# Expert-combine tail of a fused cross-attention and MoE kernel: per-chunk arrival semaphores for the gathered expert outputs, and one SBUF buffer shared between DRAM zeroing and that gather

A Trainium2 kernel in raw Bass, reviewed for correctness before it was run.

## The reference

~~~python
import numpy as np
import jax
import jax.numpy as jnp
def _softmax(x, axis=-1):
    return jax.nn.softmax(x, axis=axis)
def _gelu(x):
    return jax.nn.gelu(x, approximate=True)
def _silu(x):
    return jax.nn.silu(x)
def _sigmoid(x):
    return jax.nn.sigmoid(x)
def _layernorm(x, axis=-1, eps=1e-05):
    m = jnp.mean(x, axis=axis, keepdims=True)
    v = jnp.var(x, axis=axis, keepdims=True)
    return (x - m) / jnp.sqrt(v + eps)
def _scatter_add(tgt, idx, src, axis=0):
    return tgt.at[idx].add(src)
def _segment_sum(src, seg, n):
    return jax.ops.segment_sum(src, seg, n)
kernel_name = 'mk_xattn_ffn_d1_seqx_r8_f7d8eb'
def setup_inputs(seed: int=0):
    np.random.seed(seed)
    _w = jnp.asarray
    def _rec_inputs():
        import jax
        import jax.numpy as jnp
        _rk = jax.random.key(seed)
        x = 4.136e-05 + 0.9999 * jax.random.normal(jax.random.fold_in(_rk, 1), (32, 56, 128), jnp.float32)
        _lenS = 56 - jax.random.randint(jax.random.fold_in(_rk, 7), (32,), 0, max(1, 56 // 4) + 1, jnp.int32)
        _lenS2 = 1500 - jax.random.randint(jax.random.fold_in(_rk, 8), (32,), 0, max(1, 1500 // 4) + 1, jnp.int32)
        _ctx_1024P = jax.random.normal(jax.random.fold_in(_rk, 11), (32, 16, 128), jnp.float32)
        _ctx_1024c = jax.random.dirichlet(jax.random.fold_in(_rk, 511), 0.3 * jnp.ones((16,), jnp.float32), (32, 1500))
        _ctx_1024t = jnp.einsum('bsk,bkd->bsd', _ctx_1024c, _ctx_1024P)
        _ctx_1024t = _ctx_1024t * jax.lax.rsqrt(jnp.mean(jnp.square(_ctx_1024t)) + 1e-12) * 0.953939
        ctx_1024 = 7.22013e-05 + 1.00017 * (_ctx_1024t + 0.3 * jax.random.normal(jax.random.fold_in(_rk, 611), (32, 1500, 128), jnp.float32))
        _validS = jnp.arange(56)[None, :] < _lenS[:, None]
        _validS2 = jnp.arange(1500)[None, :] < _lenS2[:, None]
        _causal = jnp.tril(jnp.ones((56, 56), dtype=bool))
        mask_BxSxS2_bf1 = jnp.ones((32, 56, 1500), dtype=bool)
        return (x, ctx_1024, mask_BxSxS2_bf1)
    x, ctx_1024, mask_BxSxS2_bf1 = _rec_inputs()
    def _L0_xattn_setup():
        import jax, jax.numpy as jnp
        import numpy as np
        B, T, C, H = (4, 256, 128, 16)
        HD = C // H
        key = jax.random.key(seed)
        ks = jax.random.split(key, 8)
        s = 0.02
        return {'k': jax.random.normal(ks[0], (B, T, C), jnp.float32), 'q': jax.random.normal(ks[1], (B, T, C), jnp.float32), 'v': jax.random.normal(ks[2], (B, T, C), jnp.float32), 'mask': jnp.ones((B, T, T), dtype=bool), 'Wk': jax.random.normal(ks[3], (C, C), jnp.float32) * s, 'bk': jnp.zeros((C,), jnp.float32), 'Wq': jax.random.normal(ks[4], (C, C), jnp.float32) * s, 'bq': jnp.zeros((C,), jnp.float32), 'Wv': jax.random.normal(ks[5], (C, C), jnp.float32) * s, 'bv': jnp.zeros((C,), jnp.float32), 'Wo': jax.random.normal(ks[6], (C, C), jnp.float32) * s, 'bo': jnp.zeros((C,), jnp.float32)}
    _L0_xattn_all = _L0_xattn_setup()
    _L0_xattn_in = {k: v for k, v in _L0_xattn_all.items() if k in ('Wk', 'bk', 'Wq', 'bq', 'Wv', 'bv', 'Wo', 'bo')}
    del _L0_xattn_all
    def _L0_ffn_setup():
        import jax, jax.numpy as jnp
        import numpy as np
        D_MODEL = 128
        FF = 512
        E = 8
        TOP_K = 2
        CAP_FACTOR = 1.25
        B, T = (4, 256)
        def _moe_forward(x, gate_w, gate_b, w1, b1, w2, b2):
            Bb, Tt, d = x.shape
            S = Bb * Tt
            C = int(CAP_FACTOR * S / E)
            xf = x.reshape(S, d)
            logits = xf @ gate_w + gate_b
            probs = jax.nn.softmax(logits, axis=1)
            topk_p, topk_i = jax.lax.top_k(probs, TOP_K)
            topk_pn = topk_p / jnp.sum(topk_p, axis=1, keepdims=True)
            rows = jnp.arange(S)
            w_te = jnp.zeros((S, E), xf.dtype).at[rows[:, None], topk_i].set(topk_pn)
            mask = jnp.zeros((S, E), bool).at[rows[:, None], topk_i].set(True)
            rank = jnp.cumsum(mask.astype(jnp.int32), axis=0)
            slot = jnp.where(mask & (rank <= C), rank - 1, C)
            e_grid = jnp.broadcast_to(jnp.arange(E), (S, E))
            t_grid = jnp.broadcast_to(rows[:, None], (S, E))
            buf = jnp.full((E, C + 1), S, jnp.int32).at[e_grid, slot].set(t_grid)
            idx = buf[:, :C]
            valid = idx < S
            x_pad = jnp.concatenate([xf, jnp.zeros((1, d), xf.dtype)], axis=0)
            xin = x_pad[idx]
            h = jax.nn.relu(jnp.einsum('ecd,edh->ech', xin, w1) + b1[:, None, :])
            out = jnp.einsum('ech,ehd->ecd', h, w2) + b2[:, None, :]
            w_pad = jnp.concatenate([w_te, jnp.zeros((1, E), xf.dtype)], axis=0)
            tok_w = w_pad[idx, jnp.arange(E)[:, None]]
            out = out * jnp.where(valid, tok_w, 0.0)[:, :, None]
            final = jnp.zeros((S + 1, d), xf.dtype).at[idx.reshape(-1)].add(out.reshape(-1, d))[:S]
            return final.reshape(Bb, Tt, d)
        key = jax.random.key(seed)
        ks = jax.random.split(key, 7)
        s = 0.02
        return {'x': jax.random.normal(ks[0], (B, T, D_MODEL), jnp.float32), 'gate_w': jax.random.normal(ks[1], (D_MODEL, E), jnp.float32) * s, 'gate_b': jnp.zeros((E,), jnp.float32), 'w1': jax.random.normal(ks[2], (E, D_MODEL, FF), jnp.float32) * s, 'b1': jnp.zeros((E, FF), jnp.float32), 'w2': jax.random.normal(ks[3], (E, FF, D_MODEL), jnp.float32) * s, 'b2': jnp.zeros((E, D_MODEL), jnp.float32)}
    _L0_ffn_all = _L0_ffn_setup()
    _L0_ffn_in = {k: v for k, v in _L0_ffn_all.items() if k in ('gate_w', 'gate_b', 'w1', 'b1', 'w2', 'b2')}
    del _L0_ffn_all
    return {'x': x, 'ctx_1024': ctx_1024, 'mask_BxSxS2_bf1': mask_BxSxS2_bf1, 'L0_xattn_Wk': _L0_xattn_in['Wk'], 'L0_xattn_bk': _L0_xattn_in['bk'], 'L0_xattn_Wq': _L0_xattn_in['Wq'], 'L0_xattn_bq': _L0_xattn_in['bq'], 'L0_xattn_Wv': _L0_xattn_in['Wv'], 'L0_xattn_bv': _L0_xattn_in['bv'], 'L0_xattn_Wo': _L0_xattn_in['Wo'], 'L0_xattn_bo': _L0_xattn_in['bo'], 'L0_ffn_gate_w': _L0_ffn_in['gate_w'], 'L0_ffn_gate_b': _L0_ffn_in['gate_b'], 'L0_ffn_w1': _L0_ffn_in['w1'], 'L0_ffn_b1': _L0_ffn_in['b1'], 'L0_ffn_w2': _L0_ffn_in['w2'], 'L0_ffn_b2': _L0_ffn_in['b2']}
def reference(x, ctx_1024, mask_BxSxS2_bf1, L0_xattn_Wk, L0_xattn_bk, L0_xattn_Wq, L0_xattn_bq, L0_xattn_Wv, L0_xattn_bv, L0_xattn_Wo, L0_xattn_bo, L0_ffn_gate_w, L0_ffn_gate_b, L0_ffn_w1, L0_ffn_b1, L0_ffn_w2, L0_ffn_b2):
    import jax
    import jax.numpy as jnp
    def _L0_xattn_ref(k, q, v, mask, Wk, bk, Wq, bq, Wv, bv, Wo, bo):
        import jax, jax.numpy as jnp
        import numpy as np
        B, T, C, H = (4, 256, 128, 16)
        HD = C // H
        Bn, Tk, Cn = k.shape
        Tq = q.shape[1]
        hd = Cn // H
        kp = (k @ Wk + bk).reshape(Bn, Tk, H, hd).transpose(0, 2, 1, 3)
        qp = (q @ Wq + bq).reshape(Bn, Tq, H, hd).transpose(0, 2, 1, 3)
        vp = (v @ Wv + bv).reshape(Bn, Tk, H, hd).transpose(0, 2, 1, 3)
        att = jnp.einsum('bhqd,bhkd->bhqk', qp, kp) * (1.0 / jnp.sqrt(jnp.float32(hd)))
        causal = jnp.tril(jnp.ones((Tq, Tk), dtype=bool))
        m = causal[None, None, :, :] & mask[:, None, :, :]
        att = jnp.where(m, att, jnp.float32(-1000000000.0))
        att = jax.nn.softmax(att, axis=-1)
        y = jnp.einsum('bhqk,bhkd->bhqd', att, vp)
        y = y.transpose(0, 2, 1, 3).reshape(Bn, Tq, Cn)
        return y @ Wo + bo
    def _L0_ffn_ref(x, gate_w, gate_b, w1, b1, w2, b2):
        import jax, jax.numpy as jnp
        import numpy as np
        D_MODEL = 128
        FF = 512
        E = 8
        TOP_K = 2
        CAP_FACTOR = 1.25
        B, T = (4, 256)
        def _moe_forward(x, gate_w, gate_b, w1, b1, w2, b2):
            Bb, Tt, d = x.shape
            S = Bb * Tt
            C = int(CAP_FACTOR * S / E)
            xf = x.reshape(S, d)
            logits = xf @ gate_w + gate_b
            probs = jax.nn.softmax(logits, axis=1)
            topk_p, topk_i = jax.lax.top_k(probs, TOP_K)
            topk_pn = topk_p / jnp.sum(topk_p, axis=1, keepdims=True)
            rows = jnp.arange(S)
            w_te = jnp.zeros((S, E), xf.dtype).at[rows[:, None], topk_i].set(topk_pn)
            mask = jnp.zeros((S, E), bool).at[rows[:, None], topk_i].set(True)
            rank = jnp.cumsum(mask.astype(jnp.int32), axis=0)
            slot = jnp.where(mask & (rank <= C), rank - 1, C)
            e_grid = jnp.broadcast_to(jnp.arange(E), (S, E))
            t_grid = jnp.broadcast_to(rows[:, None], (S, E))
            buf = jnp.full((E, C + 1), S, jnp.int32).at[e_grid, slot].set(t_grid)
            idx = buf[:, :C]
            valid = idx < S
            x_pad = jnp.concatenate([xf, jnp.zeros((1, d), xf.dtype)], axis=0)
            xin = x_pad[idx]
            h = jax.nn.relu(jnp.einsum('ecd,edh->ech', xin, w1) + b1[:, None, :])
            out = jnp.einsum('ech,ehd->ecd', h, w2) + b2[:, None, :]
            w_pad = jnp.concatenate([w_te, jnp.zeros((1, E), xf.dtype)], axis=0)
            tok_w = w_pad[idx, jnp.arange(E)[:, None]]
            out = out * jnp.where(valid, tok_w, 0.0)[:, :, None]
            final = jnp.zeros((S + 1, d), xf.dtype).at[idx.reshape(-1)].add(out.reshape(-1, d))[:S]
            return final.reshape(Bb, Tt, d)
        return _moe_forward(x, gate_w, gate_b, w1, b1, w2, b2)
    x = x + _L0_xattn_ref(ctx_1024, _layernorm(x, axis=-1), ctx_1024, mask_BxSxS2_bf1, L0_xattn_Wk, L0_xattn_bk, L0_xattn_Wq, L0_xattn_bq, L0_xattn_Wv, L0_xattn_bv, L0_xattn_Wo, L0_xattn_bo)
    x = x + _L0_ffn_ref(_layernorm(x, axis=-1), L0_ffn_gate_w, L0_ffn_gate_b, L0_ffn_w1, L0_ffn_b1, L0_ffn_w2, L0_ffn_b2)
    return x
_drawn_inputs = setup_inputs
def setup_inputs(seed=0):
    import zlib
    import numpy as np
    out = dict(_drawn_inputs(seed))
    spreads = {'L0_xattn_bk': (0.0, 2.0),
     'L0_xattn_bq': (0.0, 2.0),
     'L0_xattn_bv': (0.0, 0.308),
     'L0_xattn_bo': (0.0, 0.1),
     'L0_ffn_gate_b': (0.0, 0.1),
     'L0_ffn_b1': (0.0, 0.495),
     'L0_ffn_b2': (0.0, 0.1)}
    factors = {'L0_xattn_Wk': 8.0, 'L0_xattn_Wq': 8.0}
    for name, (base, spread) in spreads.items():
        noise = np.random.default_rng([zlib.crc32(name.encode()), seed]).standard_normal(out[name].shape)
        drawn = base * np.exp(spread * noise) if base else spread * noise
        out[name] = jnp.asarray(drawn.astype(out[name].dtype))
    for name, factor in factors.items():
        out[name] = (out[name] * factor).astype(out[name].dtype)
    return out
~~~

## The kernel before

This version failed with a semaphore race:

~~~text
SemaphoreRace: DVE (I-1734) waits for semaphore $188 chosen_in >= 64, which can be met by SP (I-314) (incremented it to 16), SP (I-315) (incremented it to 32), SP (I-316) (incremented it to 48), SP (I-317) (incremented it to 64) and also by SP (I-318) (incremented it to 80), SP (I-319) (incremented it to 96), SP (I-320) (incremented it to 112), SP (I-321) (incremented it to 128): on hardware the wait may pass after either.
~~~

Parts that the change does not touch are left out, as marked.

~~~python
from contextlib import ExitStack
import numpy as np
import concourse.bass as bass
from concourse import mybir
B, S, S2, D = 32, 56, 1500, 128
H, HD = 16, 8
E, FF, TOP_K = 8, 512, 2
CAP = int(1.25 * B * S / E)
SLOT_TILE = 96
SLOT_TILES = 3
SLOTS = SLOT_TILE * SLOT_TILES
PAD = 64
PAIRS = B // 2
GP = 2
GROUPS = PAIRS // GP
GT = GP * 2 * PAD
KEYS = S + 1
HP = H // 2
VW = 2 * (HD + 1)
FC = FF // 128
REC = D + 2
N_DST = TOP_K * B * S
FAR = 8192.0
GONE = -1.0e30
Q_RUNS = [(0, 0, 3), (3, 0, 2), (5, 0, 1)]
K_RUNS = [(0, 0, 1), (1, 0, 1), (2, 0, 1), (3, 1, 1), (4, 1, 1), (5, 2, 1)]
SLOT6 = 6 * HD
N_STACK = len(Q_RUNS) + len(K_RUNS)
KQ = 4
KCH = 25
N_KCH = S2 // KQ // KCH
def wait(eng, sem, value):
    if isinstance(value, int) and value <= 0:
        return
    eng.wait_ge(sem, value)
def hold(eng, passed):
    eng.sem_inc(passed, 1)
def build(nc, x, ctx, mask, wk, bk, wq, bq, wv, bv, wo, bo, gate_w, gate_b, w1, b1, w2, b2, out):
    f32, bf16, i32, u8 = mybir.dt.float32, mybir.dt.bfloat16, mybir.dt.int32, mybir.dt.uint8
    ALU, ACT, X = mybir.AluOpType, mybir.ActivationFunctionType, mybir.AxisListType.X
    add, sub, mult = ALU.add, ALU.subtract, ALU.mult
    with ExitStack() as stack:
        def sb(name, shape, dt=f32):
            return stack.enter_context(nc.sbuf_tensor(name, shape, dt))
        def sem(name):
            return stack.enter_context(nc.semaphore(name))
        def dram(name, shape, dt=f32):
            return nc.dram_tensor(name, shape, dt, kind="Internal").ap()
        parts_d = dram("parts_d", (GROUPS, 2, 3, D, GT), bf16)
        slots_d = dram("slots_d", (E * SLOTS, REC))
        choice_d = dram("choice_d", (N_DST, D))
        sums_d = dram("sums_d", (KQ * B, D))
        mean_d = dram("mean_d", (B, D))
        ident = sb("ident", [128, 128])
        ident_b = sb("ident_b", [128, 128], bf16)
        causal = sb("causal", [128, S], bf16)
        before = sb("before", [128, 128], bf16)
        valid = sb("valid", [128, 128], bf16)
        slot_base_i = sb("slot_base_i", [128, E], i32)
        slot_base = sb("slot_base", [128, E])
        order_i = sb("order_i", [128, E], i32)
        order = sb("order", [128, E])
        dest_i = sb("dest_i", [128, TOP_K, PAIRS], i32)
        dest = sb("dest", [128, TOP_K, PAIRS])
        row_ok, row_far = sb("row_ok", [128, 1]), sb("row_far", [128, 1])
        minus_half = sb("minus_half", [128, GP])
        zeros = sb("zeros", [128, N_DST])
        wq_s, wk_s, wv_s, wo_s = (sb(n, [128, D]) for n in ("wq_s", "wk_s", "wv_s", "wo_s"))
        bq_s, bk_s, bqs = (sb(n, [128, 1]) for n in ("bq_s", "bk_s", "bqs"))
        bv_s, bo_s = sb("bv_s", [128, D]), sb("bo_s", [128, D])
        gw_s, gb_s = sb("gw_s", [128, E]), sb("gb_s", [128, E])
        b1_s = sb("b1_s", [128, E, FC])
        b2_s = sb("b2_s", [128, E, D])
        xs = sb("xs", [128, PAIRS, D])
        x2 = sb("x2", [128, PAIRS, D])
        m8 = sb("m8", [128, PAIRS, S], u8)
        mc = sb("mc", [128, PAIRS, S], bf16)
        some = sb("some", [128, PAIRS], bf16)
        bias = sb("bias", [128, PAIRS, PAD], bf16)
        rows_kept = sb("rows_kept", [1, 1])
        all_gone = sb("all_gone", [1, 1], i32)
        key_sum = sb("key_sum", [128, D])
        keys_c = sb("keys_c", [128, KCH, D])
        quarter = sb("quarter", [B, KQ, D])
        mean = sb("mean", [B, D])
        ctxk = sb("ctxk", [128, GP, D])
        ctxv = sb("ctxv", [128, GP, D])
        stat1, mv1 = sb("stat1", [128, GP, 6]), sb("mv1", [128, GP, 2])
        ve1, rs1 = sb("ve1", [128, GP]), sb("rs1", [128, GP])
        xn = sb("xn", [128, GP, D])
        frontT = sb("frontT", [128, 2, GT])
        qk = sb("qk", [128, 2, GT])
        rest = sb("rest", [128, 2, GT])
        parts = sb("parts", [128, 2, 3, GT], bf16)
        ctxvT = sb("ctxvT", [128, 2 * GP, 2, PAD])
        vals = sb("vals", [128, 2 * GP, HP, VW])
        q6 = sb("q6", [SLOT6, H, GT], bf16)
        k6 = sb("k6", [SLOT6, H, GT], bf16)
        row_max = sb("row_max", [128, GP, H])
        probs = [sb(f"probs{p}", [128, H, PAD]) for p in range(GP)]
        probsT = [sb(f"probsT{p}", [128, HP, 128]) for p in range(GP)]
        rden = sb("rden", [128, GP, H])
        y = sb("y", [128, GP, D])
        yT = sb("yT", [128, GT])
        stat2, mv2 = sb("stat2", [128, GP, 6]), sb("mv2", [128, GP, 2])
        ve2, rs2 = sb("ve2", [128, GP]), sb("rs2", [128, GP])
        rec = sb("rec", [128, TOP_K, GP, REC])
        xn2T = sb("xn2T", [128, GT])
        logit = sb("logit", [128, GP, E])
        lmax = sb("lmax", [128, GP])
        prob = sb("prob", [128, GP, E])
        esum = sb("esum", [128, GP])
        prob2 = sb("prob2", [128, GP, E])
        top = sb("top", [128, TOP_K, GP])
        cand = sb("cand", [128, GP, E])
        pick = sb("pick", [128, GP])
        onehot = sb("onehot", [128, TOP_K, GP, E])
        topsum = sb("topsum", [128, GP])
        taken = sb("taken", [128, GP, E], bf16)
        earlier = sb("earlier", [128, GP, E], bf16)
        over = sb("over", [128, GP, E])
        slot_e = sb("slot_e", [128, GP, E])
        slot_k = sb("slot_k", [128, TOP_K, GP, E])
        slot_i = sb("slot_i", [128, TOP_K, GP], i32)
        w1_s = [sb(f"w1_s{i}", [128, FF]) for i in range(2)]
        w2_s = [sb(f"w2_s{i}", [128, FC, D]) for i in range(2)]
        xg = [sb(f"xg{i}", [SLOT_TILE, SLOT_TILES, REC]) for i in range(2)]
        xgT = [sb(f"xgT{i}", [128, SLOTS]) for i in range(2)]
        hid = [sb(f"hid{i}", [128, FC, SLOTS]) for i in range(2)]
        obias = sb("obias", [SLOT_TILE, SLOT_TILES, D])
        ow = [sb(f"ow{i}", [SLOT_TILE, SLOT_TILES, D]) for i in range(2)]
        far_s = sb("far_s", [SLOT_TILE, SLOT_TILES])
        dst_i = [sb(f"dst_i{i}", [SLOT_TILE, SLOT_TILES], i32) for i in range(2)]
        chosen = sb("chosen", [128, TOP_K, PAIRS, D])
        bank = [stack.enter_context(nc.psum_tensor(f"bank{i}", [128, 512], f32)) for i in range(8)]
        score_b = [[bank[0], bank[1]], [bank[2], bank[0]]]
        probT_b = bank[4:6]
        post_b, front_b, mix_b = bank[3], bank[6], bank[7]
        av_p = mix_b[:, 0:HP * VW]
        post_p = post_b[:, 0:GT]
        gate_p = post_b[:, GT:GT + GP * E]
        rank_p = post_b[:, GT + GP * E:GT + 2 * GP * E]
        x_in, w_in, wl_in, mask_in = sem("x_in"), sem("w_in"), sem("wl_in"), sem("mask_in")
        ctxk_in, ctxv_in, stacks_in, parts_out = (sem(n) for n in ("ctxk_in", "ctxv_in", "stacks_in", "parts_out"))
        zero_out, mean_out, slow_dma, slow_step = (sem(n) for n in ("zero_out", "mean_out", "slow_dma", "slow_step"))
        passed = {n: sem(f"passed_{n}") for n in ("dve", "pool")}
        cleared, const_step, const_done, bias_step, bias_done = (
            sem(n) for n in ("cleared", "const_step", "const_done", "bias_step", "bias_done"))
        ident_done, vconst = sem("ident_done"), sem("vconst")
        kept_done, flag_step, flag_done, bqs_done = (sem(n) for n in ("kept_done", "flag_step", "flag_done", "bqs_done"))
        stat1_d, mv1_d, ve1_d, rs1_d, xn_d = (sem(n) for n in ("stat1_d", "mv1_d", "ve1_d", "rs1_d", "xn_d"))
        frontT_d, frontT_ev, qk_d, qk_ev = (sem(n) for n in ("frontT_d", "frontT_ev", "qk_d", "qk_ev"))
        hi_d, rest_d, mid_d, lo_d = (sem(n) for n in ("hi_d", "rest_d", "mid_d", "lo_d"))
        vT_d, vT_ev, v_d, vals_d = (sem(n) for n in ("vT_d", "vT_ev", "v_d", "vals_d"))
        score_d, max_d, sub_d, exp_d = (sem(n) for n in ("score_d", "max_d", "sub_d", "exp_d"))
        probT_d, probT_ev, av_d, rden_d, y_d = (sem(n) for n in ("probT_d", "probT_ev", "av_d", "rden_d", "y_d"))
        yT_d, yT_ev, o_d, xbo_d, x2_d = (sem(n) for n in ("yT_d", "yT_ev", "o_d", "xbo_d", "x2_d"))
        stat2_d, mv2_d, ve2_d, rs2_d, xn2_d = (sem(n) for n in ("stat2_d", "mv2_d", "ve2_d", "rs2_d", "xn2_d"))
        xn2T_d, xn2T_ev, gate_d, lsub_d, lexp_d = (sem(n) for n in ("xn2T_d", "xn2T_ev", "gate_d", "lsub_d", "lexp_d"))
        route, taken_d, rank_d, rec_d, slot_d, disp_out = (
            sem(n) for n in ("route", "taken_d", "rank_d", "rec_d", "slot_d", "disp_out"))
        we_in = [sem(f"we_in{i}") for i in range(2)]
        xg_in = [sem(f"xg_in{i}") for i in range(2)]
        xgT_d, xgT_ev, up_d, hid_a, hid_v = (sem(n) for n in ("xgT_d", "xgT_ev", "up_d", "hid_a", "hid_v"))
        down_d, far_d, dst_d, obias_d, ow_d = (sem(n) for n in ("down_d", "far_d", "dst_d", "obias_d", "ow_d"))
        comb_out = [sem(f"comb_out{i}") for i in range(2)]
        chosen_in, sum_step, out_d, out_out = (sem(n) for n in ("chosen_in", "sum_step", "out_d", "out_out"))
        block = stack.enter_context(nc.Block())
        def pipeline(eng, it):
            first, last = 1, GROUPS - 3
            for g in range(-3, first):
                it(g, g)
            with eng.Fori(first, last) as g:
                it(g, first)
            for g in range(last, GROUPS + 1):
                it(g, g)
        def stages(s):
            return (s + 3 < GROUPS, 0 <= s + 2 < GROUPS, 0 <= s + 1 < GROUPS, 0 <= s < GROUPS, 0 <= s - 1)
        xv = x.rearrange("(n j) q d -> j q n d", j=2)
        cv = ctx.rearrange("(n j) k d -> j k n d", j=2)
        mean_v = mean_d.rearrange("(n j) (o d) -> j o n d", j=2, o=1)
        maskv = mask.rearrange("(n j) q k -> j q n k", j=2)
        slots_v = slots_d.rearrange("(e t p) r -> e p t r", t=SLOT_TILES, p=SLOT_TILE)
        outv = out.rearrange("(n j) q d -> j q n d", j=2)
        choice_v = choice_d.rearrange("(k n j q) d -> k j q n d", k=TOP_K, j=2, q=S)
        w1v = w1
        w2v = w2.rearrange("e (f p) d -> e p f d", p=128)
        @block.sync
        def _(sp):
            sp.wait_ge(cleared, 1)
            for j in range(2):
                sp.dma_start(m8[PAD * j:PAD * j + S, :, :], maskv[j, :, :, 0:S]).then_inc(mask_in, 16)
            sp.wait_ge(cleared, 2)
            for j in range(2):
                sp.dma_start(xs[PAD * j:PAD * j + S, :, :], xv[j]).then_inc(x_in, 16)
            for to, frm in ((wq_s, wq), (wk_s, wk)):
                sp.dma_start(to[:], frm).then_inc(w_in, 16)
            sp.dma_start(bq_s[:], bq.rearrange("(p o) -> p o", o=1)).then_inc(w_in, 16)
            sp.dma_start(bk_s[:], bk.rearrange("(p o) -> p o", o=1)).then_inc(w_in, 16)
            sp.wait_ge(cleared, 3)
            for j in range(2):
                sp.dma_start(ctxk[PAD * j:PAD * j + S, :, :], cv[j, 0:S, 0:GP, :]).then_inc(ctxk_in, 16)
                sp.dma_start(ctxv[PAD * j:PAD * j + S, :, :], cv[j, 0:S, 0:GP, :]).then_inc(ctxv_in, 16)
            for to, frm in ((wv_s, wv), (wo_s, wo), (gw_s, gate_w)):
                sp.dma_start(to[:], frm).then_inc(wl_in, 16)
            for to, frm in ((bv_s, bv), (bo_s, bo), (gb_s, gate_b)):
                sp.dma_start(to[:], frm.partition_broadcast(128)).then_inc(wl_in, 16)
            sp.dma_start(b1_s[:], b1).then_inc(wl_in, 16)
            sp.dma_start(b2_s[:], b2.rearrange("e d -> (e d)").partition_broadcast(128)
                         .rearrange("p (e d) -> p e d", e=E)).then_inc(wl_in, 16)
            for i in range(2):
                sp.dma_start(w1_s[i][:], w1v[i]).then_inc(we_in[i], 16)
                sp.dma_start(w2_s[i][:], w2v[i]).then_inc(we_in[i], 16)
            sp.wait_ge(mean_out, 16)
            for j in range(2):
                r = PAD * j + S
                sp.dma_start(ctxk[r:r + 1, :, :], mean_v[j, :, 0:GP, :]).then_inc(ctxk_in, 16)
                sp.dma_start(ctxv[r:r + 1, :, :], mean_v[j, :, 0:GP, :]).then_inc(ctxv_in, 16)
            sp.wait_ge(cleared, 4)
            sp.dma_start(slots_d.rearrange("(p a) r -> p (a r)", p=128),
                         zeros[:, 0:E * SLOTS * REC // 128]).then_inc(zero_out, 16)
            sp.dma_start(choice_d.rearrange("(p a) r -> p (a r)", p=128), zeros[:]).then_inc(zero_out, 16)
            def load_context(tile, signal, t):
                for j in range(2):
                    r = PAD * j + S
                    sp.dma_start(tile[PAD * j:r, :, :], cv[j, 0:S, bass.ds(GP * t, GP), :]).then_inc(signal, 16)
                    sp.dma_start(tile[r:r + 1, :, :], mean_v[j, :, bass.ds(GP * t, GP), :]).then_inc(signal, 16)
            def it(g, s):
                norm, front, values, attn, router = stages(s)
                if norm and s > -3:
                    wait(sp, frontT_d, g + 3)
                    load_context(ctxk, ctxk_in, g + 3)
                if values:
                    wait(sp, score_d, 4 * g + 4)
                    sp.wait_ge(parts_out, 16 * (g + 2))
                    for to, which, runs in ((q6, 0, Q_RUNS), (k6, 1, K_RUNS)):
                        for at, part, n in runs:
                            sp.dma_start(to[HD * at:HD * (at + n), :, :],
                                         parts_d[g + 1, which, part:part + n]
                                         .rearrange("s (d h) t -> (s d) h t", h=H)).then_inc(stacks_in, 16)
                if values and s + 2 < GROUPS:
                    sp.wait_ge(vT_d, g + 2)
                    load_context(ctxv, ctxv_in, g + 2)
                if front:
                    sp.wait_ge(lo_d, g + 3)
                    sp.dma_start(parts_d[g + 2].rearrange("w s c t -> c (w s) t"),
                                 parts[:].rearrange("c w s t -> c (w s) t")).then_inc(parts_out, 16)
            pipeline(sp, it)
            def load_expert(e, i, first):
                if not first:
                    sp.wait_ge(down_d, SLOT_TILES * (e - 1))
                    sp.dma_start(w1_s[i][:], w1v[e]).then_inc(we_in[i], 16)
                    sp.dma_start(w2_s[i][:], w2v[e]).then_inc(we_in[i], 16)
                    sp.wait_ge(ow_d, e - 1)
                sp.dma_start(xg[i][:], slots_v[e]).then_inc(xg_in[i], 16)
            sp.wait_ge(disp_out, 16 * TOP_K * PAIRS)
            load_expert(0, 0, True)
            load_expert(1, 1, True)
            with sp.Fori(1, E // 2) as two:
                load_expert(2 * two, 0, False)
                load_expert(2 * two + 1, 1, False)
            for i in range(2):
                sp.wait_ge(comb_out[i], 16 * SLOT_TILES * E // 2)
            for n in range(0, PAIRS, 4):
                for k in range(TOP_K):
                    for j in range(2):
                        sp.dma_start(chosen[PAD * j:PAD * j + S, k, n:n + 4, :],
                                     choice_v[k, j, :, n:n + 4, :]).then_inc(chosen_in, 16)
                if n:
                    sp.wait_ge(out_d, n // 4)
                    for j in range(2):
                        sp.dma_start(outv[j, :, n - 4:n, :], x2[PAD * j:PAD * j + S, n - 4:n, :]).then_inc(out_out, 16)
            sp.wait_ge(out_d, PAIRS // 4)
            for j in range(2):
                sp.dma_start(outv[j, :, PAIRS - 4:, :], x2[PAD * j:PAD * j + S, PAIRS - 4:, :]).then_inc(out_out, 16)
            sp.wait_ge(out_out, 32 * PAIRS // 4)
            sp.wait_ge(parts_out, 16 * GROUPS)
            sp.wait_ge(zero_out, 32)
        @block.gpsimd
        def _(pool):
            gp = nc.gpsimd
            gp.memset(causal[:], 1.0).then_inc(const_step, 1)
            gp.memset(ident[:], 0.0).then_inc(const_step, 1)
            gp.memset(before[:], 1.0).then_inc(const_step, 1)
            pool.wait_ge(const_step, 3)
            gp.affine_select(out=ident[:], in_=ident[:], compare_op=ALU.not_equal, fill=1.0, base=0,
                             pattern=[[-1, 128]], channel_multiplier=1).then_inc(ident_done, 1)
            gp.affine_select(out=before[:], in_=before[:], compare_op=ALU.is_ge, fill=0.0, base=0,
                             pattern=[[1, 128]], channel_multiplier=-1).then_inc(const_step, 1)
            gp.memset(minus_half[:], -0.5).then_inc(const_step, 1)
            gp.iota(slot_base_i[:], [[SLOTS, E]], base=-1, channel_multiplier=0).then_inc(const_step, 1)
            gp.iota(order_i[:], [[-1, E]], base=E, channel_multiplier=0).then_inc(const_step, 1)
            gp.iota(dest_i[:], [[B * S, TOP_K], [2 * S, PAIRS]], base=1, channel_multiplier=1).then_inc(const_step, 1)
            gp.memset(mean[:], 0.0).then_inc(const_step, 1)
            for j in range(2):
                pool.wait_ge(const_step, 9 + j)
                gp.affine_select(out=causal[PAD * j:PAD * (j + 1)], in_=causal[PAD * j:PAD * (j + 1)],
                                 compare_op=ALU.is_ge, fill=0.0, base=0, pattern=[[-1, S]],
                                 channel_multiplier=1).then_inc(const_step, 1)
            pool.wait_ge(const_step, 11)
            pool.wait_ge(flag_done, 1)
            flag = pool.value_load(all_gone[0:1, 0:1], min_val=0, max_val=1)
            with pool.If(flag > 0):
                gp.memset(key_sum[:], 0.0).then_inc(slow_step, 1)
                quarters = ctx.rearrange("b (w c k) d -> (b w) c k d", w=KQ, k=KCH)
                with pool.Fori(0, N_KCH) as c:
                    pool.wait_ge(slow_step, c * KCH + 1)
                    pool.dma_start(keys_c[:], quarters[:, c]).then_inc(slow_dma, 16)
                    pool.wait_ge(slow_dma, c * 16 + 16)
                    hold(pool, passed["pool"])
                    with pool.Fori(0, KCH) as k:
# ... lines 312 to 324 left out
            def it(g, s):
# ... lines 326 to 345 left out
                if router:
# ... lines 347 to 353 left out
                    if s == 1:
                        pool.wait_ge(zero_out, 32)
                    for p in range(GP):
                        for k in range(TOP_K):
# ... lines 358 to 362 left out
            def send(e, i, n):
                pool.wait_ge(ow_d, e + 1)
                hold(pool, passed["pool"])
                for t in range(SLOT_TILES):
                    gp.indirect_dma_start(
                        out=choice_d, out_offset=bass.IndirectOffsetOnAxis(ap=dst_i[i][:, t:t + 1], axis=0),
                        in_=ow[i][:, t, :], in_offset=None, bounds_check=N_DST - 1,
                        oob_is_err=False).then_inc(comb_out[i], 16)
            with pool.Fori(0, E // 2) as two:
# ... lines 372 to 432 left out
        def _(dve):
            ve = nc.vector
            def constants():
# ... lines 436 to 442 left out
                ve.tensor_scalar(before[:], before[:], row_ok[:], None, mult).then_inc(vconst, 1)
                ve.tensor_scalar(valid[:], valid[:], row_ok[:], None, mult).then_inc(vconst, 1)
                ve.tensor_scalar(row_far[:], row_ok[:], -FAR, FAR, mult, add).then_inc(vconst, 1)
                ve.tensor_copy(order[:], order_i[:]).then_inc(vconst, 1)
                ve.tensor_copy(dest[0:PAD], dest_i[0:PAD]).then_inc(vconst, 1)
                ve.tensor_scalar(dest[PAD:128], dest_i[PAD:128], float(S - PAD), None, add).then_inc(vconst, 1)
                dve.wait_ge(vconst, 9)
                ve.tensor_scalar(slot_base[:], slot_base_i[:], row_far[:], None, add).then_inc(const_done, 1)
            ve.memset(m8[:].rearrange("p a b -> p (a b)").bitcast(i32), 0).then_inc(cleared, 1)
            ve.memset(xs[:], 0.0).then_inc(cleared, 1)
            ve.memset(ctxk[:], 0.0)
            ve.memset(ctxv[:], 0.0).then_inc(cleared, 1)
            def mask_to_bias():
                dve.wait_ge(mask_in, 32)
                dve.wait_ge(const_step, 11)
                ve.tensor_tensor(mc[:], m8[:], causal[:].unsqueeze(1).broadcast_to([128, PAIRS, S]), mult)\
                    .then_inc(bias_step, 1)
                ve.memset(bias[:], GONE).then_inc(bias_step, 1)
                dve.wait_ge(bias_step, 2)
                ve.reduce_max(some[:], mc[:], X).then_inc(bias_step, 1)
                dve.wait_ge(bias_step, 3)
                ve.tensor_scalar(bias[:, :, 0:S], mc[:], -1.0, -GONE, add, mult)
                ve.tensor_scalar(bias[:, :, S], some[:], GONE, None, mult).then_inc(bias_done, 1)
                dve.wait_ge(kept_done, 1)
                ve.reduce_sum(rows_kept[:], mix_b[0:1, 0:PAIRS], X).then_inc(flag_step, 1)
                dve.wait_ge(flag_step, 1)
                ve.tensor_scalar(all_gone[:], rows_kept[:], B * S - 0.5, None, ALU.is_lt).then_inc(flag_done, 1)
            constants()
            mask_to_bias()
            dve.wait_ge(x_in, 32)
            def norm_stats(t, tiles, stat, mv, vee, stat_d, mv_d, ve_d):
                for p in range(GP):
                    ve.bn_stats(stat[:, p, :], tiles[:, GP * t + p, :]).then_inc(stat_d, 1)
                wait(dve, stat_d, GP * (t + 1))
                hold(dve, passed["dve"])
                for p in range(GP):
                    ve.bn_aggr(mv[:, p, :], stat[:, p, :]).then_inc(mv_d, 1)
                wait(dve, mv_d, GP * (t + 1))
                ve.tensor_scalar(vee[:], mv[:, :, 1], 1e-5, None, add).then_inc(ve_d, 1)
            def clear_buffers():
                dve.wait_ge(w_in, 64)
                ve.tensor_scalar(bqs[:], bq_s[:], float(1.0 / np.sqrt(np.float32(HD))), None, mult)\
                    .then_inc(bqs_done, 1)
                ve.memset(zeros[:], 0.0).then_inc(cleared, 1)
                for p in range(GP):
                    ve.memset(probs[p][:], 0.0)
                ve.memset(earlier[:], 0.0).then_inc(cleared, 1)
                ve.memset(vals[:], 0.0).then_inc(cleared, 1)
                dve.wait_ge(cleared, 6)
                ve.memset(vals[0:PAD, :, :, HD], 1.0)
                ve.memset(vals[PAD:128, :, :, VW - 1], 1.0).then_inc(cleared, 1)
                dve.wait_ge(wl_in, 128)
            def it(g, s):
                norm, front, values, attn, router = stages(s)
                def softmax_in(p):
                    wait(dve, probT_d, 4 * (g - 1) + 2 * p + 2)
                    for i in range(2):
                        unit = 4 * g + 2 * p + i
                        scores = score_b[p][i][:].rearrange("q (h k) -> q h k", k=PAD)[:, :, 0:KEYS]
                        maxima = row_max[:, p, 8 * i:8 * i + 8]
                        dve.wait_ge(score_d, unit + 1)
                        ve.reduce_max(maxima, scores, X).then_inc(max_d, 1)
                        dve.wait_ge(max_d, unit + 1)
                        ve.tensor_tensor(probs[p][:, 8 * i:8 * i + 8, 0:KEYS], scores,
                                         maxima.unsqueeze(2).broadcast_to([128, 8, KEYS]), sub).then_inc(sub_d, 1)
                def divide(p, t):
                    dve.wait_ge(av_d, 2 * t + p + 1)
                    heads = av_p.rearrange("q (h d) -> q h d", d=HD + 1)
                    ve.reciprocal(rden[:, p, :], heads[:, :, HD]).then_inc(rden_d, 1)
                    dve.wait_ge(rden_d, 2 * t + p + 1)
                    ve.tensor_tensor(y[:, p, :].rearrange("q (h d) -> q h d", d=HD), heads[:, :, 0:HD],
                                     rden[:, p, :].unsqueeze(2).broadcast_to([128, H, HD]), mult).then_inc(y_d, 1)
                if router:
                    divide(1, g - 1)
                if s == -2:
                    clear_buffers()
                if attn:
                    softmax_in(0)
                    dve.wait_ge(v_d, g + 1)
                    wait(dve, av_d, 2 * g)
                    for j in range(2):
                        half = slice(PAD * j, PAD * (j + 1))
                        last = ve.tensor_tensor(
                            vals[half, :, :, (HD + 1) * j:(HD + 1) * j + HD],
                            front_b[half, :].rearrange("k (b h two d) -> k b h two d", b=2 * GP, two=2, d=HD)[:, :, :, j, :],
                            bv_s[half, :].rearrange("k (h two d) -> k h two d", two=2, d=HD)[:, :, j, :]
                            .unsqueeze(1).broadcast_to([PAD, 2 * GP, HP, HD]), add)
# ... lines 530 to 610 left out
                    step(ve.reciprocal(topsum[:], topsum[:]))
                    after()
                    ve.tensor_tensor(rec[:, :, :, D], top[:], topsum[:].unsqueeze(1).broadcast_to([128, TOP_K, GP]),
                                     mult).then_inc(rec_d, 1)
                    dve.wait_ge(rank_d, g)
                    rank = rank_p.rearrange("q (p e) -> q p e", e=E)
                    step(ve.tensor_scalar(over[:], rank, CAP + 0.5, FAR, ALU.is_gt, mult))
                    step(ve.tensor_tensor(earlier[:, 0, :], earlier[:, 1, :], taken[:, 1, :], add))
                    step(ve.tensor_tensor(slot_e[:], rank, slot_base[:].unsqueeze(1).broadcast_to([128, GP, E]), add))
                    after()
                    step(ve.tensor_tensor(slot_e[:], slot_e[:], over[:], add))
                    after()
                    step(ve.tensor_tensor(slot_k[:], onehot[:], slot_e[:].unsqueeze(1)
                                          .broadcast_to([128, TOP_K, GP, E]), mult))
                    after()
                    with nc.allow_low_precision(reason="slots are whole numbers, summed in float32"):
                        ve.reduce_sum(slot_i[:], slot_k[:], X).then_inc(slot_d, 1)
                    assert steps[0] == ROUTE, steps
            ROUTE = 23
            pipeline(dve, it)
            def expert(e, i):
                dve.wait_ge(xg_in[i], 8 * (e - i) + 16)
                wait(dve, comb_out[i], 8 * SLOT_TILES * (e - i))
                ve.tensor_scalar(far_s[:], xg[i][:, :, D + 1], 0.5, FAR, ALU.is_lt, mult).then_inc(far_d, 1)
                dve.wait_ge(far_d, e + 1)
                ve.scalar_tensor_tensor(dst_i[i][:], xg[i][:, :, D + 1], -1.0, far_s[:], add, add).then_inc(dst_d, 1)
                for f in (1, 3):
                    dve.wait_ge(up_d, FC * e + f + 1)
                    ve.tensor_scalar(hid[i][:, f, :], bank[f][:, 0:SLOTS], b1_s[:, e, f:f + 1], 0.0, add, ALU.max)\
                        .then_inc(hid_v, 1)
                dve.wait_ge(down_d, SLOT_TILES * (e + 1))
                ve.tensor_tensor(obias[:], bank[6 + i][0:SLOT_TILE, 0:SLOT_TILES * D].rearrange("s (t d) -> s t d", d=D),
                                 b2_s[0:SLOT_TILE, e, :].unsqueeze(1).broadcast_to([SLOT_TILE, SLOT_TILES, D]), add)\
                    .then_inc(obias_d, 1)
                dve.wait_ge(obias_d, e + 1)
                ve.tensor_tensor(ow[i][:], obias[:],
                                 xg[i][:, :, D:D + 1].broadcast_to([SLOT_TILE, SLOT_TILES, D]), mult).then_inc(ow_d, 1)
            with dve.Fori(0, E // 2) as two:
                expert(2 * two, 0)
                expert(2 * two + 1, 1)
            dve.wait_ge(dst_d, E)
            for c in range(PAIRS // 4):
                n = 4 * c
                dve.wait_ge(chosen_in, 64 * (c + 1))
                ve.tensor_tensor(chosen[:, 0, n:n + 4, :], chosen[:, 0, n:n + 4, :], chosen[:, 1, n:n + 4, :], add)\
                    .then_inc(sum_step, 1)
                dve.wait_ge(sum_step, c + 1)
                ve.tensor_tensor(x2[:, n:n + 4, :], x2[:, n:n + 4, :], chosen[:, 0, n:n + 4, :], add).then_inc(out_d, 1)
        @block.tensor
        def _(pe):
            mm, tr = nc.tensor.matmul, nc.tensor.transpose
            pe.wait_ge(const_done, 1)
            pe.wait_ge(bias_step, 3)
            mm(mix_b[0:1, 0:PAIRS], valid[:, 0:1], some[:], start=True, stop=True).then_inc(kept_done, 1)
            def it(g, s):
                norm, front, values, attn, router = stages(s)
                def scores(p):
                    for i in range(2):
                        wait(pe, sub_d, 4 * g + ((0, -2), (-1, 1))[p][i])
                        rows = bias[:, GP * g + p, :].unsqueeze(1).broadcast_to([128, 8, PAD])
                        mm(score_b[p][i][:], ident_b[:], rows, start=True, stop=False, skip_group_check=True)
                        for h in range(8):
                            for j in range(2):
                                cols = slice(128 * p + PAD * j, 128 * p + PAD * (j + 1))
                                last = mm(score_b[p][i][PAD * j:PAD * (j + 1), PAD * h:PAD * (h + 1)],
                                          q6[:, 8 * i + h, cols], k6[:, 8 * i + h, cols], start=False, stop=True,
                                          skip_group_check=True)
                        last.then_inc(score_d, 1)
                def transpose_probs(p):
                    pe.wait_ge(exp_d, 2 * g + p + 1)
                    for i in range(2):
                        wait(pe, probT_ev, 4 * g + 2 * p + i - 1)
                        for h in range(4):
                            hp = 4 * i + h
                            last = tr(probT_b[i][:, 128 * h:128 * (h + 1)],
                                      probs[p][:, 2 * hp:2 * hp + 2, :].rearrange("q h k -> q (h k)"), ident[:])
                        last.then_inc(probT_d, 1)
                def mix_values(p):
                    pe.wait_ge(probT_ev, 4 * g + 2 * p + 2)
                    pe.wait_ge(vals_d, 2 * (g + 1))
                    wait(pe, y_d, 2 * g + p)
                    for j in range(2):
                        for hp in range(HP):
                            last = mm(av_p[PAD * j:PAD * (j + 1), VW * hp:VW * (hp + 1)],
                                      probsT[p][:, hp, PAD * j:PAD * (j + 1)], vals[:, GP * p + j, hp, :],
                                      start=True, stop=True, skip_group_check=True)
                    last.then_inc(av_d, 1)
                if s == -2:
                    pe.wait_ge(w_in, 64)
                if attn:
                    if s == 0:
                        pe.wait_ge(bias_done, 1)
                        pe.wait_ge(cleared, 7)
                    pe.wait_ge(stacks_in, 16 * N_STACK * (g + 1))
                    scores(0)
# ... lines 706 to 806 left out
def kernel(x, ctx_1024, mask_BxSxS2_bf1, L0_xattn_Wk, L0_xattn_bk, L0_xattn_Wq, L0_xattn_bq, L0_xattn_Wv,
# ... lines 808 to 827 left out
    for name, a in arrays.items():
        a = np.ascontiguousarray(a)
        feed[f"{name}_in"] = a
        ins.append(nc.dram_tensor(f"{name}_in", a.shape, mybir.dt.from_np(a.dtype), kind="ExternalInput").ap())
    out = nc.dram_tensor("out", (B, S, D), mybir.dt.float32, kind="ExternalOutput").ap()
# ... lines 833 to 835 left out
~~~

## The change

The last phase loads each token's two expert outputs from `choice_d` in four chunks of four pairs, adds them, adds the residual and stores the result. Each chunk now has its own semaphore, `chosen_in[c]`, so the vector engine's wait of 64 stands for exactly the four loads of that chunk. The block of zeros that clears `slots_d` and `choice_d` becomes a view of `chosen`. One memset of `chosen` therefore supplies those zeros, defines the padding rows that the final adds read, and gives back the SBUF of the separate `zeros` tensor.

~~~diff
--- before.py
+++ after.py
@@ -63,9 +63,8 @@
         dest_i = sb("dest_i", [128, TOP_K, PAIRS], i32)
         dest = sb("dest", [128, TOP_K, PAIRS])
         row_ok, row_far = sb("row_ok", [128, 1]), sb("row_far", [128, 1])
         minus_half = sb("minus_half", [128, GP])
-        zeros = sb("zeros", [128, N_DST])
         wq_s, wk_s, wv_s, wo_s = (sb(n, [128, D]) for n in ("wq_s", "wk_s", "wv_s", "wo_s"))
         bq_s, bk_s, bqs = (sb(n, [128, 1]) for n in ("bq_s", "bk_s", "bqs"))
         bv_s, bo_s = sb("bv_s", [128, D]), sb("bo_s", [128, D])
         gw_s, gb_s = sb("gw_s", [128, E]), sb("gb_s", [128, E])
@@ -131,8 +130,9 @@
         ow = [sb(f"ow{i}", [SLOT_TILE, SLOT_TILES, D]) for i in range(2)]
         far_s = sb("far_s", [SLOT_TILE, SLOT_TILES])
         dst_i = [sb(f"dst_i{i}", [SLOT_TILE, SLOT_TILES], i32) for i in range(2)]
         chosen = sb("chosen", [128, TOP_K, PAIRS, D])
+        zeros = chosen[:].rearrange("p k n d -> p (k n d)")[:, 0:N_DST]
         bank = [stack.enter_context(nc.psum_tensor(f"bank{i}", [128, 512], f32)) for i in range(8)]
         score_b = [[bank[0], bank[1]], [bank[2], bank[0]]]
         probT_b = bank[4:6]
         post_b, front_b, mix_b = bank[3], bank[6], bank[7]
@@ -163,9 +163,10 @@
         xg_in = [sem(f"xg_in{i}") for i in range(2)]
         xgT_d, xgT_ev, up_d, hid_a, hid_v = (sem(n) for n in ("xgT_d", "xgT_ev", "up_d", "hid_a", "hid_v"))
         down_d, far_d, dst_d, obias_d, ow_d = (sem(n) for n in ("down_d", "far_d", "dst_d", "obias_d", "ow_d"))
         comb_out = [sem(f"comb_out{i}") for i in range(2)]
-        chosen_in, sum_step, out_d, out_out = (sem(n) for n in ("chosen_in", "sum_step", "out_d", "out_out"))
+        chosen_in = [sem(f"chosen_in{c}") for c in range(PAIRS // 4)]
+        sum_step, out_d, out_out = (sem(n) for n in ("sum_step", "out_d", "out_out"))
         block = stack.enter_context(nc.Block())
         def pipeline(eng, it):
             first, last = 1, GROUPS - 3
             for g in range(-3, first):
@@ -218,9 +219,9 @@
                 sp.dma_start(ctxv[r:r + 1, :, :], mean_v[j, :, 0:GP, :]).then_inc(ctxv_in, 16)
             sp.wait_ge(cleared, 4)
             sp.dma_start(slots_d.rearrange("(p a) r -> p (a r)", p=128),
                          zeros[:, 0:E * SLOTS * REC // 128]).then_inc(zero_out, 16)
-            sp.dma_start(choice_d.rearrange("(p a) r -> p (a r)", p=128), zeros[:]).then_inc(zero_out, 16)
+            sp.dma_start(choice_d.rearrange("(p a) r -> p (a r)", p=128), zeros).then_inc(zero_out, 16)
             def load_context(tile, signal, t):
                 for j in range(2):
                     r = PAD * j + S
                     sp.dma_start(tile[PAD * j:r, :, :], cv[j, 0:S, bass.ds(GP * t, GP), :]).then_inc(signal, 16)
@@ -264,9 +265,9 @@
             for n in range(0, PAIRS, 4):
                 for k in range(TOP_K):
                     for j in range(2):
                         sp.dma_start(chosen[PAD * j:PAD * j + S, k, n:n + 4, :],
-                                     choice_v[k, j, :, n:n + 4, :]).then_inc(chosen_in, 16)
+                                     choice_v[k, j, :, n:n + 4, :]).then_inc(chosen_in[n // 4], 16)
                 if n:
                     sp.wait_ge(out_d, n // 4)
                     for j in range(2):
                         sp.dma_start(outv[j, :, n - 4:n, :], x2[PAD * j:PAD * j + S, n - 4:n, :]).then_inc(out_out, 16)
@@ -482,9 +483,9 @@
             def clear_buffers():
                 dve.wait_ge(w_in, 64)
                 ve.tensor_scalar(bqs[:], bq_s[:], float(1.0 / np.sqrt(np.float32(HD))), None, mult)\
                     .then_inc(bqs_done, 1)
-                ve.memset(zeros[:], 0.0).then_inc(cleared, 1)
+                ve.memset(chosen[:], 0.0).then_inc(cleared, 1)
                 for p in range(GP):
                     ve.memset(probs[p][:], 0.0)
                 ve.memset(earlier[:], 0.0).then_inc(cleared, 1)
                 ve.memset(vals[:], 0.0).then_inc(cleared, 1)
@@ -650,9 +651,9 @@
                 expert(2 * two + 1, 1)
             dve.wait_ge(dst_d, E)
             for c in range(PAIRS // 4):
                 n = 4 * c
-                dve.wait_ge(chosen_in, 64 * (c + 1))
+                dve.wait_ge(chosen_in[c], 64)
                 ve.tensor_tensor(chosen[:, 0, n:n + 4, :], chosen[:, 0, n:n + 4, :], chosen[:, 1, n:n + 4, :], add)\
                     .then_inc(sum_step, 1)
                 dve.wait_ge(sum_step, c + 1)
                 ve.tensor_tensor(x2[:, n:n + 4, :], x2[:, n:n + 4, :], chosen[:, 0, n:n + 4, :], add).then_inc(out_d, 1)
~~~

## The check

The check is the build for the chip, then a run in the instruction-level simulator with its race detector on. The run must end, and the outputs must be finite and agree with the reference within bounds. The ways it can end:

A. it passes
B. a data race: two accesses to the same memory (SBUF, PSUM or DRAM) that nothing orders, a PSUM bank conflict among them
C. a semaphore race: a wait that different increments can meet, or an increment or clear that is not ordered with a wait and can change what the wait sees
D. deadlock or hang: instructions wait on each other for ever, whether the build finds the cycle, the simulator stops, or the run times out
E. NaN or inf turns up in an output or on the way
F. wrong values: finite, but they differ from the reference by more than the check allows
G. a read of memory that was never written or still holds another tile's data, or an access out of bounds
H. the build refuses the kernel: no space, an operand or instruction that the hardware rules do not allow, or a check of the builder such as low-precision accumulation
I. the chip stops the program with an error

## The review, before the run

**Semaphore counts in the changed tail.** For each `n`, SP issues `TOP_K` × 2 = 4 loads, each `.then_inc(chosen_in[n // 4], 16)`. Each `chosen_in[c]` therefore ends at exactly 64, and `dve.wait_ge(chosen_in[c], 64)` needs all four. Loads of a later chunk raise a different semaphore, which removes the ambiguity reported earlier. `n // 4` runs over 0..3 and the list holds `PAIRS // 4` = 4. Three more semaphores move the last one from about $191 to $194, below 256.

**Other waits in the tail.** `sum_step` and `out_d` are raised once per chunk by DVE, in order. SP waits for `out_d` 1, 2, 3 and then 4. `out_out` gets 8 × 16 = 128, and SP waits for `32 * PAIRS // 4` = 128. `parts_out` reaches 16 × 8 = 128 and `zero_out` reaches 32. Each final wait asks for the full total.

**Deadlock.** SP issues chunks 0 and 1 before it waits for `out_d` 1. DVE needs only chunk 0 for that. The same lead holds on each later trip.

**Shared buffer: sizes.** `chosen` has 2 × 16 × 128 = 4096 floats per partition, and `zeros` takes the first `N_DST` = 3584. Zeroing `slots_d` uses 8 × 288 × 130 / 128 = 2340 columns, and `choice_d` needs 28 × 128 = 3584. Both fit. The merge of `k n d` is contiguous, and slicing a view is done elsewhere in the file. SBUF use falls by 14 KiB per partition.

**Shared buffer: write before the zeroing DMAs.** `ve.memset(chosen[:], 0.0)` is the fourth increment of `cleared`, all of them from DVE. SP's `wait_ge(cleared, 4)` stands before both zeroing DMAs.

**Shared buffer: reuse.** This is the place that deserves the least trust. SP later writes `chosen` while the zeroing DMAs were once reading it, and SP's own `zero_out` wait comes only at the very end. The order goes through Pool. The router runs `pool.wait_ge(zero_out, 32)` at `s == 1`, which is the first router pass and covers every trip of that loop. The record scatters come after it and raise `disp_out`. SP waits for `16 * TOP_K * PAIRS` on `disp_out` before the expert loads, and for both `comb_out` totals (16 × 3 × 4 = 192 each) before it writes `chosen`. The chain is closed.

**Padding rows.** The final adds read all 128 partitions, but the loads fill only rows 0..55 and 64..119. Rows 56..63 and 120..127 now hold zeros from the memset. DVE's later `wait_ge(cleared, 6)` orders that write with its own reads.

**Chunk overlap.** Chunk `c + 1` lands in other columns of `chosen` than those DVE is adding. The output DMA reads `x2[..., n-4:n, :]` while DVE works on later columns.

**Parts the change does not touch.** The earlier run stopped at the first `chosen_in` wait, after all experts, so attention, routing and dispatch had already run under the detector. The visible index arithmetic agrees with the reference. `dest` subtracts 8 for the second half, and empty records give 8191, beyond `N_DST - 1`. Capacity 280 fits in 288 slots, and dropped rows of `choice_d` stay zero.

**Numerics.** Routing drops many tokens, since the mean load is 448 against a capacity of 280, so a flipped choice would move later slots. The Q/K products use three bf16 parts, which leaves few near ties. The host-side layout is not shown, and no final output had been compared before, so some chance of wrong values remains.

Chances: A 78%, B 5%, C 4%, D 1%, E 2%, F 7%, G 1%, H 2%, I 0%.

Forecast: A

## The result

The version passed the check.

## Why

**Arrival of the chunks.** The earlier version ran and decides this point. Its report names a wait for `chosen_in >= 64`, which is `64 * (c + 1)` at `c` = 0. It lists eight SP increments, up to 128. SP issues the four loads of chunk 0 and the four of chunk 1 before its first `out_d` wait, so both chunks could meet that one threshold.

Now every load raises `chosen_in[n // 4]`, and the wait is `dve.wait_ge(chosen_in[c], 64)`. Four loads of 16 make exactly 64, so the wait can pass only when all four have landed. The Trainium skill's page "DMA: Bandwidth & Descriptors" says why this matters on hardware: early engine completions of a later DMA can fill a shared count.

Keeping `64 * (c + 1)` with the split semaphores would have hung chunk 1, which would wait for 128 on a semaphore that ends at 64 (not run).

**Zeros inside `chosen`, first use.** The memset of `chosen` keeps its place as the fourth `cleared` increment. SP's `sp.wait_ge(cleared, 4)` precedes both zeroing DMAs. They use 2340 and 3584 columns of a 4096-column buffer.

**Zeros inside `chosen`, reuse.** The gather overwrites the bytes that the zeroing DMAs read. SP waits for `zero_out` itself only at its very end, so the order comes through another engine:

- Pool's `pool.wait_ge(zero_out, 32)` stands at `s == 1`, the first router pass, ahead of the loop whose lines, left out here, issue the record scatters.
- SP waits for `disp_out` at 16 × 2 × 16 = 512 before it loads the expert inputs, and for both `comb_out` totals of 192 before the gather.

The gather therefore follows the full `zero_out`.

**Padding rows.** The final adds read all 128 partitions, but the loads write only rows 0–55 and 64–119. `ve.memset(chosen[:], 0.0)` defines the rest. The width of that memset matters. `zeros` covers columns 0–3583, and column 3584 is `k` = 1, `n` = 12. A memset of the view alone would leave the `k` = 1 padding rows of the last chunk unwritten by any visible line, and that chunk's first add would read them (not run).

**The tail's other counts.** `sum_step` and `out_d` are raised only by DVE, once per chunk. `out_out` is shared by eight stores, but SP waits only for the full 128. SP leads DVE by one chunk, so no wait depends on work that SP has still to issue.

**What the evidence does not settle.** The visible lines of the earlier version contain no write to the padding rows of `chosen` before the adds that read them. Whether it would have failed there next is open, because it stopped at the semaphore first and some lines are left out. The mask drawn is all ones, so `rows_kept` should be 1792 and `all_gone` 0, though the first fill of `valid` is among the lines left out. The `pool.If(flag > 0)` branch is then skipped, and the pass says nothing about its values. How far the outputs were from the allowed bounds is not shown.

## On a chip

The DMA waits in the tail ask for full semaphore totals, which the Trainium skill's page "DMA: Bandwidth & Descriptors" gives as the point at which all data has landed, so reading the code shows no gap in those waits on a chip. Numerics stay open: the page "ScalarE: Activation LUTs" reports measured `exp` errors of up to 165 ULP, and a small difference ahead of the top-2 choice could change a route and, through the capacity ranks, the slots of later tokens. Nothing shown tells how closely the simulator follows the chip in this.

## The review in hindsight

The forecast was right. Two steps decided it: counting each `chosen_in[c]` to exactly 64, and following the reuse of `chosen` through Pool's `zero_out` wait, `disp_out` and `comb_out` instead of relying on SP's late wait.

Two spots were thinner. The review says the padding rows "now hold zeros from the memset", which is true. It did not remark that this depends on clearing all of `chosen` and not only the `zeros` view, which ends 512 columns short. The sizes 4096 and 3584 were already in its own text, so the check was one subtraction away.

The sentence that the precision "leaves few near ties" was not counted from anything. Near ties depend on the drawn data and weights, and the pass shows only that the outputs agreed within bounds. Keeping 7% on wrong values was the fair way to carry that doubt.

## What to carry to other kernels

When several DMAs in flight raise one semaphore, a wait on a partial count can be met by the wrong ones. Give each chunk its own semaphore, and reset the threshold to that chunk's own total. When one buffer takes over a second job, trace the order from the last access of the old use to the first write of the new one, across engines if need be. Check too that its initial clear covers every element that a later full-width read touches.
